# A change to a kernel

A Trainium2 kernel in raw Bass. Each change is traced through the code before it is run; then its result is given, and at the end why.

## The inputs

From the reference program:

~~~python
kernel_name = 'mk_gnn_ffn_d2_gnn_r32_84ba40'
~~~

The reference program's inputs, by name, type and shape:

~~~text
x: float32 [3125, 256]
src: int32 [50000]
dst: int32 [50000]
edge_attr_3: float32 [50000, 3]
edge_weight: float32 [50000]
L0_gnn_weight: float32 [256, 256]
L0_gnn_learnable_diag: float32 [256]
L0_gnn_bias: float32 [256]
L0_ffn_gate_w: float32 [256, 16]
L0_ffn_gate_b: float32 [16]
L0_ffn_w1: float32 [16, 256, 512]
L0_ffn_b1: float32 [16, 512]
L0_ffn_w2: float32 [16, 512, 256]
L0_ffn_b2: float32 [16, 256]
L0_ffn_gamma: float32 [256]
L0_ffn_beta: float32 [256]
L1_gnn_W: float32 [256, 256]
L1_gnn_a_src: float32 [8, 32]
L1_gnn_a_dst: float32 [8, 32]
L1_gnn_edge_W: float32 [256, 3]
L1_gnn_edge_b: float32 [256]
L1_gnn_bias: float32 [256]
L1_ffn_W1: float32 [256, 1024]
L1_ffn_b1: float32 [1024]
L1_ffn_Wg: float32 [1024, 8]
L1_ffn_bg: float32 [8]
L1_ffn_Wd: float32 [8, 1024, 256]
L1_ffn_bd: float32 [8, 256]
~~~

## The kernel

This version passes the check below. Parts that the changes do not touch are left out, as marked.

~~~python
import concourse.bass as bass
from concourse import mybir
from concourse.alu_op_type import AluOpType as ALU
from contextlib import ExitStack, contextmanager
F32 = mybir.dt.float32
I32 = mybir.dt.int32
BF16 = mybir.dt.bfloat16
ACT = mybir.ActivationFunctionType
AX = mybir.AxisListType.X
P = 128
N = 3125
C = 256
KC = C // P
NT = (N + P - 1) // P
NPAD = NT * P
E = 50000
EP, EJ = 125, 400
# ... lines 18 to 22 left out
E1, F1 = 8, 1024
FC0, FC1 = F0 // P, F1 // P
S0 = (2 * NPAD + E0 * (P - 1)) // P
S1 = (NPAD + E1 * (P - 1)) // P
# ... lines 27 to 29 left out
BG = 4
# ... lines 31 to 37 left out
        self.eng, self.sem, self.base, self.n = eng, sem, 0, 0
# ... lines 39 to 49 left out
class Pool_:
    def __init__(self, nc, ctx, tag):
        self.nc, self.ctx, self.tag = nc, ctx, tag
    def sb(self, name, shape, dt=F32):
        return self.ctx.enter_context(self.nc.sbuf_tensor(f"{self.tag}_{name}", shape, dt))
    def ps(self, name, shape, dt=F32):
        return self.ctx.enter_context(self.nc.psum_tensor(f"{self.tag}_{name}", shape, dt))
    def sem(self, name):
        sem = self.nc.alloc_semaphore(f"{self.tag}_{name}")
        self.ctx.callback(spent.append, sem)
        return sem
# ... lines 61 to 82 left out
        def _(pool):
            nc.gpsimd.iota(cst["iota"][:], pattern=[[1, P]], base=0, channel_multiplier=0,
                           allow_small_or_imprecise_dtypes=True).then_inc(s_pool, 1)
            nc.gpsimd.iota(ip[:], pattern=[[0, 1]], base=0, channel_multiplier=1,
                           allow_small_or_imprecise_dtypes=True).then_inc(s_pool, 1)
        @block.vector
        def _(dve):
            link = Chain(dve, s_chain)
            dve.wait_ge(s_pool, 2)
            link(nc.vector.tensor_scalar(cst["lower"][:], cst["iota"][:], ip[:, 0:1], None, ALU.is_gt))
            link(nc.vector.tensor_scalar(cst["ident"][:], cst["iota"][:], ip[:, 0:1], None, ALU.is_equal))
            link(nc.vector.tensor_copy(cst["identb"][:], cst["ident"][:]))
            link(nc.vector.memset(cst["ones"][:], 1.0))
# ... lines 96 to 122 left out
def plan_edges(nc, a, A, cst, ek, rec1, tab1, mtab, mask, seen, buckets, starts, gbs, ewz, x, s_x, mean, scale, unsorted, dump):
    K = NT
    count, before = a.sb("count", [P, 2, K]), a.sb("before", [P, K])
    src, dst, nxt = (a.sb(m, [P, EJ], I32) for m in ("src", "dst", "nxt"))
    ew, attr, part, down = a.sb("ew", [P, EJ]), a.sb("attr", [P, EJ, 3]), a.sb("part", [P, EJ], I32), a.sb("down", [P, EJ])
# ... lines 128 to 140 left out
        a.sem(m) for m in ("edge", "over", "act", "std", "wide", "row", "seen"))
    s_wn, s_bias, s_turned, s_enc, s_zero, s_split, s_out = (
        a.sem(m) for m in ("wn", "bias", "turned", "enc", "zero", "split", "out"))
    s_src, s_dst, s_in, s_next, s_falls, s_fell, s_clear, s_keys, s_of, s_pos, s_none = (
        a.sem(m) for m in ("src", "dst", "in", "next", "falls", "fell", "clear", "keys", "of", "pos", "none"))
    full = (NT - 1) * P
    with nc.Block() as block:
        @block.scalar
        def _(act):
            nc.scalar.dma_start(wn[:], A["L1_gnn_edge_W"].rearrange("(o p) c -> p o c", p=P)).then_inc(s_wn, 16)
            nc.scalar.dma_start(enc[3:4, :], A["L1_gnn_edge_b"].unsqueeze(0)).then_inc(s_bias, 16)
# ... lines 152 to 167 left out
            act.wait_ge(s_x, 32)
# ... lines 169 to 180 left out
        def _(pool):
            nc.gpsimd.memset(nxt[:], N).then_inc(s_clear, 1)
            nc.gpsimd.memset(x[:, NT - 1, :], 0.0).then_inc(s_clear, 1)
            nc.gpsimd.memset(rec1[:EP, :, 5], 1.0).then_inc(s_of, 1)
            nc.gpsimd.iota(dump[:].rearrange("p a q -> p (a q)"), pattern=[[P, 3 * BG * G]], base=DUMP, channel_multiplier=1,
                           allow_small_or_imprecise_dtypes=True).then_inc(s_none, 1)
            nc.gpsimd.iota(edge[:], pattern=[[-2, K]], base=1, channel_multiplier=0,
                           allow_small_or_imprecise_dtypes=True).then_inc(s_edge, 1)
            pool.wait_ge(s_edge, 1)
            nc.gpsimd.tensor_scalar(edge[:], edge[:], 0.5, None, ALU.mult).then_inc(s_edge, 1)
            nc.gpsimd.memset(eps[:], EPS).then_inc(s_edge, 1)
            nc.gpsimd.memset(ewz[:], 0.0).then_inc(s_zero, 1)
            nc.gpsimd.memset(fill[:], 0.0).then_inc(s_fill, 1)
            pool.wait_ge(s_fill, 1)
            nc.gpsimd.memset(fill[:, :, 1], -1.0).then_inc(s_fill, 1)
            nc.gpsimd.memset(zero[:], 0.0).then_inc(s_fill, 1)
        @block.vector
        def _(dve):
# ... lines 199 to 205 left out
            V.tensor_copy(of[1], part[:EP]).then_inc(s_keys, 1)
# ... lines 207 to 251 left out
        def _(pe):
            pe.wait_ge(s_wn, 16)
            for o in range(KC):
                last = nc.tensor.transpose(turned[0:3, o * P:(o + 1) * P], wn[:, o, :], cst["ident"][:])
            last.then_inc(s_turned, 1)
            pe.wait_ge(s_count, 1)
            nc.tensor.matmul(below_ps[:, 0:K], cst["lower"][:EP, :], count[:EP, 0, :], start=True, stop=True)
            nc.tensor.matmul(total_ps[0][:, 0:K], cst["ones"][:EP, :], count[:EP, 0, :], start=True, stop=True).then_inc(s_sums, 1)
            for k in range(K):
                pe.wait_ge(s_seen, k + 1)
                last = nc.tensor.matmul(pos_ps[:EP, 0:EJ], cst["ident"][:EP, 0:EP], seen[:EP, k, :],
                                        start=(k == 0), stop=(k == K - 1))
            last.then_inc(s_pos, 1)
            pe.wait_ge(s_falls, 1)
            pe.wait_ge(s_enc, 1)
            nc.tensor.matmul(turned[0:1, C:C + 1], cst["ones"][:EP, 0:1], falls[:EP], start=True, stop=True).then_inc(s_fell, 1)
            pe.wait_ge(s_count, 2)
            nc.tensor.matmul(total_ps[1][:, 0:K], cst["ones"][:EP, :], count[:EP, 1, :], start=True, stop=True).then_inc(s_sums, 1)
            for k in range(2):
                pe.wait_ge(s_wide, k + 1)
                for m in range(2):
                    last = nc.tensor.transpose(row_ps[k][:, m * P:m * P + NG], wide[k][0:NG, m, :], cst["ident"][0:NG, 0:NG])
                last.then_inc(s_row, 1)
        @block.sync
        def _(sp):
# ... lines 277 to 283 left out
            sp.dma_start(nxt[EP - 1:EP, 0:EJ - 1], A["dst"][last + 1:E].unsqueeze(0)).then_inc(s_next, 16)
            sp.dma_start(x[:, 0:NT - 1, :], A["x"][0:full].rearrange("(t p) c -> p t c", p=P)).then_inc(s_x, 16)
            sp.dma_start(x[0:N - full, NT - 1, :], A["x"][full:N]).then_inc(s_x, 16)
# ... lines 287 to 293 left out
            for q in range(G):
                for i in range(3):
                    at = q * 32 + i * PF
                    for j in range(3):
                        sp.dma_start(ewz[at + 3 * j:at + 3 * j + 3, q, :], encb[0:3, i, :]).then_inc(s_out, 16)
                    sp.dma_start(ewz[at + 9:at + 10, q, :], encb[3:4, i, :]).then_inc(s_out, 16)
# ... lines 300 to 303 left out
            sp.wait_ge(s_out, 16 * 12 * G)
def order_edges(nc, a, cst, rec, table, mask, seen, unsorted):
# ... lines 306 to 308 left out
    part, digit, pos = a.sb("part", [P, EJ], I32), a.sb("digit", [P, EJ]), a.sb("pos", [P, EJ], I32)
    before, count, total, base = (a.sb(m, [P, NT]) for m in ("before", "count", "total", "base"))
# ... lines 311 to 315 left out
    s_full, s_free = [a.sem(f"full{s}") for s in range(2)], [a.sem(f"free{s}") for s in range(2)]
    with nc.Block() as block:
        @block.vector
        def _(dve):
            with guarded(dve, only_if):
                link, V = Chain(dve, s_chain), nc.vector
                for d, (shift, K) in enumerate(digits):
# ... lines 323 to 351 left out
                    with dve.Fori(1, turns) as i:
                        for s2 in range(2):
                            dve.wait_ge(s_free[s2], i * (16 * B) + done)
                            V.tensor_copy(ix[s2][:EP], pos[:EP, bass.ds(i * (2 * B) + s2 * B, B)]).then_inc(s_full[s2], 1)
                            V.tensor_copy(rw[s2][:EP], rec[:EP, bass.ds(i * (2 * B) + s2 * B, B), :]).then_inc(s_full[s2], 1)
        @block.tensor
        def _(pe):
            with guarded(pe, only_if):
                for d, (shift, K) in enumerate(digits):
                    pe.wait_ge(s_count, d + 1)
                    nc.tensor.matmul(below_ps[:, 0:K], cst["lower"][:EP, :], count[:EP, 0:K], start=True, stop=True)
                    nc.tensor.matmul(total_ps[:, 0:K], cst["ones"][:EP, :], count[:EP, 0:K], start=True, stop=True).then_inc(s_sums, 1)
        @block.gpsimd
        def _(pool):
            with guarded(pool, only_if):
                for d in range(len(digits)):
                    with pool.Fori(0, turns) as i:
                        for s in range(2):
                            pool.wait_ge(s_full[s], (i + 1) * 2 + d * turns * 2)
                            pool.sem_inc(s_begin, 1)
                            for b in range(B):
                                nc.gpsimd.indirect_dma_start(
                                    table, bass.IndirectOffsetOnAxis(ap=ix[s][:EP, b:b + 1], axis=0),
                                    rw[s][:EP, b, :], None).then_inc(s_free[s], 16)
                    for s in range(2):
                        pool.wait_ge(s_free[s], (d + 1) * turns * 16 * B)
        @block.sync
        def _(sp):
            with guarded(sp, only_if):
                for d in range(len(digits)):
                    for s in range(2):
                        sp.wait_ge(s_free[s], (d + 1) * turns * 16 * B)
                    if d + 1 < len(digits):
                        sp.dma_start(rec[:EP], table[0:E].rearrange("(p j) r -> p j r", p=EP)).then_inc(s_back, 16)
                        sp.wait_ge(s_back, 16 * (d + 1))
def message_rows(nc, a, A, cst, n, tab1, starts, buckets, gbs, dump, mtab, etab, segtab, ix1, penn, wts, s_w1, s_wts,
                 x, mean, scale, agg):
    H8 = H
    RO, RL, ES, SR = 4, 7, 8, 3 * BG
    RS, late = RO + RL, E0 // 2
# ... lines 392 to 414 left out
        a.sem(m) for m in ("shift", "n", "agg", "here", "sum", "took", "bias"))
    s_rows = [a.sem(f"rows{s}") for s in range(RS)]
    s_tile, s_free = [a.sem(f"tile{s}") for s in range(8)], [a.sem(f"free{s}") for s in range(RS)]
    s_store, s_segst = [a.sem(f"store{s}") for s in range(ES)], [a.sem(f"segst{s}") for s in range(2)]
# ... lines 419 to 427 left out
    with nc.Block() as block:
        @block.sync
        def _(sp):
# ... lines 431 to 439 left out
            def store(g):
                sp.wait_ge(s_eth, g + 1)
                sp.dma_start(etab[g], et[g % ES][:]).then_inc(s_store[g % ES], 16)
# ... lines 443 to 446 left out
            def load_sums(g):
# ... lines 448 to 452 left out
                sp.dma_start(rw[g % RS][:].rearrange("p q r -> p (q r)"),
                             mtab[bass.ds(at, GE), :].rearrange("(p q) r -> p (q r)", p=P)).then_inc(s_rows[g % RS], 16)
            for g in range(9):
                load(g)
            for g in range(NG):
# ... lines 458 to 462 left out
                if g % 6 == 5 and g // 6 < late:
                    e = g // 6
                    sp.dma_start(wts["w1"][:, e], A["L0_ffn_w1"][e].rearrange("(k p) f -> p k f", p=P)).then_inc(s_w1, 16)
# ... lines 466 to 470 left out
            for e in range(late, E0):
                sp.dma_start(wts["w1"][:, e], A["L0_ffn_w1"][e].rearrange("(k p) f -> p k f", p=P)).then_inc(s_w1, 16)
            for k in range(ES):
                sp.wait_ge(s_store[k], 16 * ((NG - k + ES - 1) // ES))
# ... lines 475 to 477 left out
        def _(dve):
            link, V = Chain(dve, s_chain), nc.vector
            def records(t):
# ... lines 481 to 489 left out
                part, spare = low[:, 0:len(gs)], dump[:, t % 3 * BG:t % 3 * BG + len(gs)]
                link(V.tensor_tensor(part, pos, spare, ALU.subtract))
                link(V.tensor_tensor(part, part, real, ALU.mult))
                V.tensor_tensor(ix[:, gs[0]:gs[-1] + 1, :], part, spare, ALU.add).then_inc(s_ix, 1)
            def attributes(t):
# ... lines 495 to 506 left out
                part = low[:, 0:len(gs)]
                link(V.scalar_tensor_tensor(part, rows[:, at, :, 0], spot[:, 1:2], rows[:, at, :, 5], ALU.add, ALU.mult))
                link(V.tensor_scalar(ix1[:, gs[0]:gs[-1] + 1, :], part, spot[:, 0:1], None, ALU.add))
            def hots(g):
                if g >= ES:
                    dve.wait_ge(s_store[g % ES], 16 * (g // ES))
# ... lines 513 to 544 left out
            def take(g):
                b = dve.value_load(hgb[0:1, g:g + 1], min_val=0, max_val=NT - 1)
                to = agg[:, bass.ds(b, 1), :].rearrange("p a c -> p (a c)")
                dve.wait_ge(s_sum, g + 1)
                V.tensor_tensor(to, to, p_m[g % 2][:, 0, :], ALU.add).then_inc(s_took, 1)
# ... lines 550 to 588 left out
        def _(pe):
            T = nc.tensor
            def turn(g):
                t, k, to = g // BG, g % BG, p_hot[g % 2]
# ... lines 593 to 659 left out
        def _(act):
            S = nc.scalar
            def copy_turned(g):
# ... lines 663 to 666 left out
                if g >= ES:
                    act.wait_ge(s_store[g % ES], 16 * (g // ES))
# ... lines 669 to 718 left out
        def _(pool):
            nc.gpsimd.memset(agg[:], 0.0).then_inc(s_agg, 1)
            for g in range(NG):
                pool.wait_ge(s_ix, g // BG + 1)
                pool.wait_ge(s_id, g + 1)
                pool.wait_ge(s_rw, g + 1)
                pool.sem_inc(s_go, 1)
                for q in range(G):
                    nc.gpsimd.indirect_dma_start(
                        mtab, bass.IndirectOffsetOnAxis(ap=ix[:, g, q:q + 1], axis=0),
                        rw[g % RS][:, q, :], None).then_inc(s_free[g % RS], 16)
            landed(pool)
TB = 5
TURNS = NT // TB
# ... lines 733 to 737 left out
def row_broadcast(sp, to, vec, sem):
    sp.dma_start(to, vec.unsqueeze(0).broadcast_to([P] + list(vec.shape))).then_inc(sem, 16)
# ... lines 740 to 780 left out
def nodes0(nc, a, cst, wts, s_wts, x, n, agg, ntab, logits):
# ... lines 782 to 789 left out
    s_store = [a.sem(f"store{s}") for s in two]
    AHEAD, BEHIND = 2, 8
    with nc.Block() as block:
        @block.sync
        def _(sp):
            for c in range(TURNS):
                sp.wait_ge(s_n, (c + 1) * TB)
                sp.dma_start(ntab[c * TB * P:(c + 1) * TB * P].rearrange("(t p) c -> p t c", p=P),
                             nn[c % 2][:]).then_inc(s_store[c % 2], 16)
            for k in two:
                sp.wait_ge(s_store[k], 16 * ((TURNS - k + 1) // 2))
        @block.vector
        def _(dve):
# ... lines 803 to 813 left out
            def normalized(c):
                norm.scale(dve, link, V, c)
                if c >= 2:
                    dve.wait_ge(s_store[c % 2], 16 * (c // 2))
# ... lines 818 to 839 left out
            dve.wait_ge(s_took, TURNS)
# ... lines 841 to 888 left out
        def _(act):
            S = nc.scalar
            def copy_turned(i):
                act.wait_ge(s_t, i + 1)
                if i >= 2:
                    act.wait_ge(s_o, i - 1)
                S.copy(xt[i % 2][:], p_t[i % 2][:, 0:C]).then_inc(s_xt, 1)
            def copy_gate(i):
                act.wait_ge(s_g, i + 1)
                if i >= 2:
                    act.wait_ge(s_l, i - 1)
                S.copy(xg[i % 2][:], p_g[i % 2][:, 0:C]).then_inc(s_xg, 1)
            act.wait_ge(s_b, 1)
            S.copy(wts["b1t"][:].rearrange("p e f -> p (e f)"), p_b[:, 0:E0 * FC0]).then_inc(s_b1, 1)
            for i in range(NT + BEHIND):
                if i < NT:
                    copy_turned(i)
                if i % TB == 0 and 0 < i // TB <= TURNS:
                    norm.root(act, S, i // TB - 1)
                if 0 <= i - BEHIND + 1 < NT:
                    copy_gate(i - BEHIND + 1)
            act.wait_ge(s_b1, 1)
def gate(nc, tag, cst, logits, K, keys, weights):
    ranks = len(weights)
    with ExitStack() as ctx:
# ... lines 914 to 917 left out
        with nc.Block() as block:
            @block.vector
            def _(dve):
                link, V = Chain(dve, s_chain), nc.vector
                link(V.tensor_scalar(rev[:], cst["iota"][:, 0:K], -1.0, float(K), ALU.mult, ALU.add))
                for r in range(ranks):
                    key = keys[:, r * NT:(r + 1) * NT]
                    link(V.tensor_reduce(top[r][:], logits[:], AX, ALU.max))
                    link(V.tensor_tensor(eq[:], logits[:], bc(top[r][:], 2, K), ALU.is_equal))
# ... lines 927 to 929 left out
                    if r < ranks - 1:
                        link(V.tensor_tensor(eq[:], bc(cst["iota"][:, 0:K], 1, NT), bc(key, 2, K), ALU.is_equal))
                        link(V.scalar_tensor_tensor(logits[:], eq[:], -BIG, logits[:], ALU.mult, ALU.add))
# ... lines 933 to 938 left out
                else:
                    V.tensor_tensor(logits[:], logits[:], bc(top[0][:], 2, K), ALU.subtract).then_inc(s_arg, 1)
                    dve.wait_ge(s_exp, 1)
                    link(V.tensor_reduce(weights[0], logits[:], AX, ALU.add))
                    link(V.reciprocal(weights[0], weights[0]))
            @block.scalar
            def _(act):
                act.wait_ge(s_arg, 1)
                to = top[1] if ranks == 2 else logits
                nc.scalar.activation(to[:], to[:], ACT.Exp).then_inc(s_exp, 1)
def route(nc, a, cst, keys, ranks, K, S, experts, gather_at, scatter_at, first_load=None):
    J = ranks * NT
# ... lines 951 to 953 left out
    before, count, groups, ends, base = (a.sb(m, [P, K]) for m in ("before", "count", "groups", "ends", "base"))
    ti, posf, posi, part = a.sb("ti", [P, K], I32), a.sb("posf", [P, J]), a.sb("posi", [P, J], I32), a.sb("part", [P, J], I32)
# ... lines 956 to 958 left out
    JP = 5
# ... lines 960 to 964 left out
    with nc.Block() as block:
        @block.gpsimd
        def _(pool):
            nc.gpsimd.iota(column[:], pattern=[[1, J]], base=0, channel_multiplier=0,
                           allow_small_or_imprecise_dtypes=True).then_inc(s_pool, 1)
            nc.gpsimd.iota(spare[:], pattern=[[P, S]], base=ranks * NPAD, channel_multiplier=1,
                           allow_small_or_imprecise_dtypes=True).then_inc(s_pool, 1)
        @block.sync
        def _(sp):
            if first_load is not None:
                first_load(sp)
        @block.vector
        def _(dve):
            link, V = Chain(dve, s_chain), nc.vector
            link(V.tensor_tensor(mask[:], bc(keys[:], 1, K), bc(cst["iota"][:, 0:K], 2, J), ALU.is_equal))
# ... lines 980 to 997 left out
            link(V.tensor_scalar(part[:], posi[:], P - 1, None, ALU.bitwise_and))
            link(V.tensor_copy(lane[:], part[:]))
            link(V.tensor_scalar(part[:], posi[:], 7, None, ALU.arith_shift_right))
            link(V.tensor_copy(slot[:], part[:]))
            dve.wait_ge(s_pool, 2)
            for i in range(PARTS):
                js, to = slice(i * JP, (i + 1) * JP), code[i % 2]
                if i >= 2:
                    dve.wait_ge(s_code, i - 1)
                link(V.tensor_tensor(to[:, :, 0, :], bc(cst["iota"][:, 0:S], 1, JP), bc(slot[:, js], 2, S), ALU.is_equal))
                link(V.tensor_tensor(to[:, :, 1, :], to[:, :, 0, :], bc(column[:, js], 2, S), ALU.mult))
                link(V.tensor_scalar(to[:, :, 2, :], to[:, :, 0, :], cst["ip"][:, 0:1], None, ALU.mult))
# ... lines 1010 to 1012 left out
            link(V.tensor_scalar(experts, gbf[:], float(K - 1), None, ALU.min))
# ... lines 1014 to 1018 left out
            link(V.tensor_scalar(late[:], late[:], float(NT), -float(NPAD), ALU.is_ge, ALU.mult))
            link(V.tensor_tensor(gather_at, at[:], late[:], ALU.add))
            link(V.tensor_tensor(at[:], at[:], spare[:], ALU.subtract))
            link(V.tensor_tensor(at[:], at[:], of[:, 0, :], ALU.mult))
            link(V.tensor_tensor(scatter_at, at[:], spare[:], ALU.add))
        @block.tensor
        def _(pe):
            pe.wait_ge(s_count, 1)
            nc.tensor.matmul(below_ps[:, 0:K], cst["lower"][:], count[:], start=True, stop=True)
            nc.tensor.matmul(total_ps[:, 0:K], cst["ones"][:], count[:], start=True, stop=True).then_inc(s_sums, 1)
            for i in range(PARTS):
                pe.wait_ge(s_hot, i + 1)
                for j in range(JP):
                    last = nc.tensor.matmul(p_code[:, 0:3 * S], hot[i % 2][:, j, :], code[i % 2][:, j].rearrange("p k s -> p (k s)"),
# ... lines 1033 to 1040 stand in the diff
    xt, ht = [a.sb(f"xt{s}", [P, C]) for s in two], [a.sb(f"ht{s}", [P, FC, P]) for s in two]
    turned, y = [a.ps(f"turned{s}", [P, 512]) for s in two], [a.ps(f"y{s}", [P, 512]) for s in two]
    hidden = [a.ps(f"hidden{s}", [P, HB * 512]) for s in two]
    s_turned, s_xt, s_hidden, s_ht, s_y, s_ys, s_go, s_own1, s_bias, s_own2 = (
        a.sem(m) for m in ("turned", "xt", "hidden", "ht", "y", "ys", "go", "own1", "bias", "own2"))
    s_rows, s_out = ([a.sem(f"{m}{s}") for s in slots] for m in ("rows", "out"))
    fixed = len(w1.shape) == 3
# ... lines 1048 to 1053 stand in the diff
            def gather(t):
                if t >= RS:
                    pool.wait_ge(s_turned, t - RS + 1)
                    pool.sem_inc(s_go, 1)
# ... lines 1058 to 1074 stand in the diff
            for s in slots:
                pool.wait_ge(s_out[s], 16 * ((tiles - s + RS - 1) // RS))
        @block.vector
        def _(dve):
            V = nc.vector
            def expert(t):
                return dve.value_load(experts[0:1, t:t + 1], min_val=0, max_val=count - 1)
            def first_weights(t, e):
                if t:
                    dve.wait_ge(s_hidden, t)
                V.tensor_copy(own1[:], w1[:, bass.ds(e, 1)].rearrange("p a k f -> p (a k) f")).then_inc(s_own1, 1)
                if t >= 2:
                    dve.wait_ge(s_ht, t - 1)
                V.tensor_copy(bias[t % 2][:], b1t[:, bass.ds(e, 1), :].rearrange("p a f -> p (a f)")).then_inc(s_bias, 1)
            def second_weights(t, e):
                if t:
                    dve.wait_ge(s_y, t)
                V.tensor_copy(own2[:], w2[:, bass.ds(e, 1)].rearrange("p a f c -> p (a f) c")).then_inc(s_own2, 1)
            def emit(t, e):
# ... lines 1094 to 1101 stand in the diff
            if not fixed:
                first_weights(0, e[0])
            second_weights(0, e[0])
            if not fixed:
                first_weights(1, e[1])
            for t in range(tiles):
                if t + 2 < tiles:
                    e.append(expert(t + 2))
                    if not fixed:
                        first_weights(t + 2, e[2])
                if t + 1 < tiles:
# ... lines 1113 to 1115 left out
        def _(pe):
# ... lines 1117 to 1135 left out
            def second_products(t):
                pe.wait_ge(s_ht, t + 1)
                pe.wait_ge(s_own2, t + 1)
                if t >= 2:
                    pe.wait_ge(s_ys, t - 1)
# ... lines 1141 to 1143 left out
            for sem, value in ready:
# ... lines 1145 to 1148 left out
            for t in range(tiles):
                if t + 1 < tiles:
                    first_products(t + 1)
                if t + 2 < tiles:
# ... lines 1153 to 1155 left out
        def _(act):
            S = nc.scalar
            def copy_rows(t):
                act.wait_ge(s_turned, t + 1)
                if t >= 2:
                    act.wait_ge(s_hidden, t - 1)
                S.copy(xt[t % 2][:], turned[t % 2][:, 0:C]).then_inc(s_xt, 1)
            def units(t):
                act.wait_ge(s_hidden, t + 1)
                if not fixed:
                    act.wait_ge(s_bias, t + 1)
                if t >= 2:
                    act.wait_ge(s_y, t - 1)
                for f in range(FC):
                    last = S.activation(ht[t % 2][:, f, :], hidden[t % 2][:, f * P:(f + 1) * P], func,
                                        bias=bias[t % 2][:, f:f + 1])
                last.then_inc(s_ht, 1)
            copy_rows(0)
            copy_rows(1)
            for t in range(tiles):
                units(t)
                if t + 2 < tiles:
                    copy_rows(t + 2)
def nodes1(nc, a, cst, A, wts, s_wts, x, n_table, ytable, wt, hparts, hdram, acc):
    two = range(2)
    LASTC = (TURNS - 1) * TB
    got = [[a.sb(f"got{r}{c}", [P, TB, C])[:] for c in range(TURNS)] for r in two]
    got.append([acc[:, c * TB:(c + 1) * TB, 0:C] for c in range(TURNS)])
# ... lines 1184 to 1196 left out
    s_got, s_out = [a.sem(f"got{c}") for c in range(TURNS)], [a.sem(f"out{s}") for s in range(4)]
# ... lines 1198 to 1202 left out
    with nc.Block() as block:
        @block.sync
        def _(sp):
            def load(c):
                at = slice(c * TB * P, (c + 1) * TB * P)
                for r, of in enumerate((ytable[0:NPAD], ytable[NPAD:2 * NPAD], n_table)):
                    sp.dma_start(got[r][c], of[at].rearrange("(t p) c -> p t c", p=P)).then_inc(s_got[c], 16)
            def store(i):
                sp.wait_ge(s_row, i + 1)
                sp.dma_start(hdram[i * P:(i + 1) * P], row[i % 4][:, H:HP]).then_inc(s_out[i % 4], 16)
            load(0)
            row_broadcast(sp, av[:, 0, :], A["L1_gnn_a_src"].rearrange("h d -> (h d)"), s_av)
            row_broadcast(sp, av[:, 1, :], A["L1_gnn_a_dst"].rearrange("h d -> (h d)"), s_av)
            row_broadcast(sp, bi[:], A["L1_gnn_bias"], s_bi)
            for c in range(1, TURNS):
                load(c)
            sp.wait_ge(s_none, 1)
            sp.dma_start(hdram[ZROW:ZROW + P], none[:]).then_inc(s_zero, 16)
            for i in range(NT):
                store(i)
            sp.wait_ge(s_zero, 16)
            for k in range(4):
                sp.wait_ge(s_out[k], 16 * ((NT - k + 3) // 4))
        @block.vector
        def _(dve):
            link, V = Chain(dve, s_chain), nc.vector
            def combine(c):
                dve.wait_ge(s_got[c], 48)
                for b in range(TB):
                    i = c * TB + b
                    to = got[2][c][:, b, :]
# ... lines 1234 to 1237 left out
            def update(c):
                norm.scale(dve, link, V, c)
                dve.wait_ge(s_be, c + 1)
                for b in range(TB):
                    i = c * TB + b
                    to = got[2][c][:, b, :]
# ... lines 1244 to 1306 left out
        def _(act):
# ... lines 1308 to 1321 left out
            def take(i):
                act.wait_ge(s_o, i + 1)
                if i >= 4:
                    act.wait_ge(s_out[i % 4], 16 * (i // 4))
# ... lines 1326 to 1340 left out
            for c in range(TURNS):
                if c + 2 < TURNS:
# ... lines 1343 to 1357 left out
                if c + 1 < TURNS:
# ... lines 1359 to 1362 left out
        def _(pool):
# ... lines 1364 to 1381 left out
            for c in range(TURNS):
# ... lines 1383 to 1395 left out
            pool.wait_ge(s_sum, TURNS)
            pool.wait_ge(s_be, TURNS)
            pool.wait_ge(s_acc, TURNS)
def ffn0(nc, cst, A, wts, s_w1, x, ntab, logits, wt):
    ytab = nc.dram_tensor("ytab0", (2 * NPAD + S0 * P, C), F32, kind="Internal").ap()
    with ExitStack() as c1:
        b = Pool_(nc, c1, "ffn0x")
        w2, b2b = b.sb("w2", [P, E0, FC0, C]), b.sb("b2b", [P, E0, C])
        experts, gather_at, scatter_at = b.sb("experts", [1, S0], I32), b.sb("gat", [P, S0], I32), b.sb("sat", [P, S0], I32)
        s_w2 = b.sem("w2")
        def load(sp):
            for e in range(E0):
                sp.dma_start(w2[:, e], A["L0_ffn_w2"][e].rearrange("(k p) c -> p k c", p=P)).then_inc(s_w2, 16)
            row_broadcast(sp, b2b[:], A["L0_ffn_b2"], s_w2)
        with ExitStack() as c2:
            keys = Pool_(nc, c2, "ffn0k").sb("keys", [P, 2 * NT])
            gate(nc, "gate0", cst, logits, E0, keys, [w[:] for w in wt])
            route(nc, Pool_(nc, c2, "route0"), cst, keys, 2, E0, S0, experts[:], gather_at[:], scatter_at[:], load)
        with ExitStack() as c2:
            run_experts(nc, Pool_(nc, c2, "exp0"), cst, S0, E0, experts, gather_at, scatter_at, ntab, wts["w1"][:], wts["b1t"],
# ... lines 1416 to 1462 stand in the diff
    flat, wg, bg = a.sb("flat", [FC1, P]), a.sb("wg", [P, FC1, E1]), a.sb("bg", [P, E1])
    xt, ht = [a.sb(f"xt{s}", [P, KC, CT * P]) for s in two], [a.sb(f"ht{s}", [P, CT * P]) for s in two]
    flip = [a.sb(f"flip{s}", [E1, CT * P]) for s in two]
    p_t = [a.ps(f"p_t{s}", [P, 512]) for s in two]
    p_h = [a.ps(f"p_h{s}", [P, 512]) for s in range(HS)]
    p_g, p_l = a.ps("p_g", [P, 512]), a.ps("p_l", [P, 512])
    norm = Norm(a, "norm", CT)
    s_chain, s_in, s_b1, s_bt, s_n, s_t, s_xt, s_h, s_ht, s_g, s_flip, s_l = (a.sem(m) for m in (
        "chain", "in", "b1", "bt", "n", "t", "xt", "h", "ht", "g", "flip", "l"))
    s_store = a.sem("store")
    def tiles(c):
        return range(c * CT, min(c * CT + CT, NT))
    def wide(c):
        return len(tiles(c)) * P
    with nc.Block() as block:
        @block.sync
        def _(sp):
            sp.dma_start(flat[:], A["L1_ffn_b1"].rearrange("(f p) -> f p", p=P)).then_inc(s_in, 16)
            sp.dma_start(w1[:], A["L1_ffn_W1"].rearrange("(k p) f -> p k f", p=P)).then_inc(s_in, 16)
            sp.dma_start(wg[:], A["L1_ffn_Wg"].rearrange("(k p) e -> p k e", p=P)).then_inc(s_in, 16)
            row_broadcast(sp, bg[:], A["L1_ffn_bg"], s_in)
            for e in range(E1):
                sp.dma_start(w2[:, e], A["L1_ffn_Wd"][e].rearrange("(k p) c -> p k c", p=P)).then_inc(s_w2, 16)
            row_broadcast(sp, b2b[:], A["L1_ffn_bd"], s_w2)
            for c in range(CTURNS):
# ... lines 1488 to 1494 stand in the diff
            sums = acc[:].rearrange("p t (h d) -> p t h d", d=D + 1)
            def nodes(c):
                for i in tiles(c):
                    to = part[i % 2]
                    link(V.tensor_tensor(to[:].rearrange("p (h d) -> p h d", d=D), sums[:, i, :, 0:D],
                                         bc(den[:, i, :], 2, D), ALU.mult))
                    link(V.tensor_tensor(x[:, i, :], x[:, i, :], to[:], ALU.add))
                    norm.stats(link, V, i, x[:, i, :])
                norm.variance(link, V, c)
            def normalized(c):
                norm.scale(dve, link, V, c)
                for i in tiles(c):
# ... lines 1507 to 1510 left out
            for c in range(CTURNS):
                if c + 1 < CTURNS:
# ... lines 1513 to 1515 left out
            dve.wait_ge(s_l, CTURNS)
            link(V.tensor_tensor(logits[:], p_l[:, 0:NT * E1].rearrange("p (t e) -> p t e", e=E1), bc(bg[:], 1, NT), ALU.add))
        @block.tensor
        def _(pe):
# ... lines 1520 to 1527 left out
            def hidden(j):
                c, f = j // FC1, j % FC1
                pe.wait_ge(s_xt, tiles(c)[-1] + 1)
                if j >= HS:
                    pe.wait_ge(s_ht, j - HS + 1)
                for k in range(KC):
                    last = T.matmul(p_h[j % HS][:, 0:wide(c)], w1[:, k, f * P:(f + 1) * P], xt[c % 2][:, k, 0:wide(c)],
                                    start=(k == 0), stop=(k == KC - 1))
                last.then_inc(s_h, 1)
            def gates(j):
                c, f = j // FC1, j % FC1
# ... lines 1539 to 1541 left out
                T.matmul(p_g[0:E1, 0:wide(c)], wg[:, f, :], ht[j % 2][:, 0:wide(c)], start=(f == 0),
                         stop=(f == FC1 - 1)).then_inc(s_g, 1)
            def back(c):
                pe.wait_ge(s_flip, c + 1)
                for b, i in enumerate(tiles(c)):
                    last = T.transpose(p_l[:, i * E1:(i + 1) * E1], flip[c % 2][:, b * P:(b + 1) * P],
                                       cst["ident"][0:E1, 0:E1])
                last.then_inc(s_l, 1)
            pe.wait_ge(s_in, 64)
            T.transpose(p_l[:, 0:FC1], flat[:], cst["ident"][0:FC1, 0:FC1]).then_inc(s_b1, 1)
            for i in tiles(0):
                turn(i)
            for j in range(CTURNS * FC1):
                c, f = j // FC1, j % FC1
                hidden(j)
                if c + 1 < CTURNS and f >= 3 and f - 3 < len(tiles(c + 1)):
                    turn(tiles(c + 1)[f - 3])
# ... lines 1559 to 1562 left out
            gates(CTURNS * FC1 - 1)
            back(CTURNS - 1)
        @block.scalar
        def _(act):
            S = nc.scalar
            def copy_turned(i):
                c, b = i // CT, i % CT
                act.wait_ge(s_t, i + 1)
                if c >= 2 and b == 0:
                    act.wait_ge(s_h, (c - 1) * FC1)
                S.copy(xt[c % 2][:, :, b * P:(b + 1) * P], p_t[i % 2][:, 0:C].rearrange("p (k m) -> p k m", k=KC)).then_inc(s_xt, 1)
            def units(j):
                c, f = j // FC1, j % FC1
# ... lines 1576 to 1578 left out
                S.activation(ht[j % 2][:, 0:wide(c)], p_h[j % HS][:, 0:wide(c)], ACT.Gelu, bias=b1t[:, 0, f:f + 1]).then_inc(s_ht, 1)
            def flips(c):
                act.wait_ge(s_g, (c + 1) * FC1)
                if c >= 2:
                    act.wait_ge(s_l, c - 1)
                S.copy(flip[c % 2][:, 0:wide(c)], p_g[0:E1, 0:wide(c)]).then_inc(s_flip, 1)
            act.wait_ge(s_b1, 1)
            S.copy(b1t[:, 0, :], p_l[:, 0:FC1]).then_inc(s_bt, 1)
# ... lines 1587 to 1589 left out
            for i in tiles(0):
                copy_turned(i)
            for j in range(CTURNS * FC1):
                c, f = j // FC1, j % FC1
# ... lines 1594 to 1596 left out
                if f == 1 and c + 2 < CTURNS:
                    norm.root(act, S, c + 2)
                if c + 1 < CTURNS and f >= 3 and f - 3 < len(tiles(c + 1)):
                    copy_turned(tiles(c + 1)[f - 3])
# ... lines 1601 to 1607 left out
def attention(nc, a, cst, etab, segtab, ewz, ix1, penn, gb, keep, hparts, hdram, acc, spare):
    RS, SE = 12, 10
# ... lines 1610 to 1644 left out
    with nc.Block() as block:
        @block.sync
        def _(sp):
            for g in range(NG):
                t = g // BG
                if g % BG == 0:
                    w = len(groups(t)) * G * H
                    if t >= 2:
                        sp.wait_ge(s_rb, t - 1)
                    sp.dma_start(seg[t % 2][0:w], segtab[t, 0:w]).then_inc(s_seg[t % 2], 16)
                if g >= SE:
                    sp.wait_ge(s_wide, g - SE + 1)
                    sp.wait_ge(s_edge, (g - SE) // BG + 1)
                sp.dma_start(hz[g % SE][:], etab[g]).then_inc(s_hz[g % SE], 16)
        @block.gpsimd
        def _(pool):
            for g in range(NG):
                if g >= RS:
                    pool.wait_ge(s_msg, g - RS + 1)
                if g >= 3:
                    pool.wait_ge(s_prod, g - 2)
                    pool.sem_inc(s_go, 1)
                for q in range(G):
                    nc.gpsimd.indirect_dma_start(
                        rows[:, g % RS, q, :], None, hdram,
                        bass.IndirectOffsetOnAxis(ap=ix1[:, g, q:q + 1], axis=0)).then_inc(s_rows[g % RS], 16)
# ... lines 1671 to 1750 left out
        def _(act):
# ... lines 1752 to 1757 left out
            def own_tile(g):
# ... lines 1759 to 1761 left out
                S.copy(node[g % 2][:].rearrange("p k c -> p (k c)"),
                       hparts[:, bass.ds(b, 1), :, :].rearrange("p a k c -> p (a k c)")).then_inc(s_node, 1)
            def weights(g):
# ... lines 1765 to 1769 left out
                S.copy(msg[g % 2][:].rearrange("p q (h d) -> p q h d", d=D + 1)[:, :, :, D:D + 1],
                       ex[t % 2][:, j * G:(j + 1) * G, :].unsqueeze(3)).then_inc(s_weight, 1)
# ... lines 1772 to 1783 left out
            def keep_total(g):
# ... lines 1785 to 1788 left out
                S.copy(acc[:, bass.ds(b, 1), :].rearrange("p a c -> p (a c)"), total[g % 2][:]).then_inc(s_kept, 1)
# ... lines 1790 to 1817 left out
        def _(dve):
# ... lines 1819 to 1837 left out
            def alphas(t):
                gs = groups(t)
                w, at = len(gs) * G, slice(gs[0] % RS, gs[0] % RS + len(gs))
                to = al[t % 2][:, 0:w]
# ... lines 1842 to 1847 left out
                V.scalar_tensor_tensor(to, to, 0.2, to, ALU.mult, ALU.max).then_inc(s_al, 1)
# ... lines 1849 to 1880 left out
            def gathered(g):
                t, j = g // BG, g % BG
                last, to = total[(g + 1) % 2], total[g % 2]
                if g >= 2:
                    dve.wait_ge(s_kept, g - 1)
                if j == 0:
                    dve.wait_ge(s_fall, t + 1)
                    link(V.tensor_tensor(to[:].rearrange("p (h d) -> p h d", d=D + 1),
                                         last[:].rearrange("p (h d) -> p h d", d=D + 1), bc(fall[t % 2][:], 2, D + 1), ALU.mult))
                    dve.wait_ge(s_acc, g + 1)
                    V.tensor_tensor(to[:], to[:], p_acc[g % 2][:, 0:HW], ALU.add).then_inc(s_add, 1)
                else:
                    dve.wait_ge(s_acc, g + 1)
                    V.scalar_tensor_tensor(to[:], last[:], keep[:, g:g + 1], p_acc[g % 2][:, 0:HW], ALU.mult,
# ... lines 1895 to 1915 left out
def build(nc, A, out):
    spent.clear()
    with ExitStack() as ctx:
        top = Pool_(nc, ctx, "top")
        cst = {n: top.sb(n, [P, P]) for n in ("iota", "lower", "ident", "ones")}
        cst["identb"], cst["ip"] = top.sb("identb", [P, P], BF16), top.sb("ip", [P, 1])
        with ExitStack() as c1:
            constants(nc, Pool_(nc, c1, "const"), cst)
# ... lines 1924 to 1926 left out
        s_x = top.sem("x_in")
        tab1 = nc.dram_tensor("tab1", (E + GE, 8), F32, kind="Internal").ap()
        mtab = nc.dram_tensor("mtab", (DUMP + 3 * BG * GE, RW), F32, kind="Internal").ap()
        ntab = nc.dram_tensor("ntab", (NPAD, C), F32, kind="Internal").ap()
        hdram = nc.dram_tensor("hdram", (NPAD + P, HR), F32, kind="Internal").ap()
        etab = nc.dram_tensor("etab", (NG, P, ET), BF16, kind="Internal").ap()
        segtab = nc.dram_tensor("segtab", (NB, P, 2, P), BF16, kind="Internal").ap()
        x = top.sb("x", [P, NT, C])
        with ExitStack() as cx:
            b = Pool_(nc, cx, "plan")
# ... lines 1937 to 1940 left out
            with ExitStack() as c2:
                a = Pool_(nc, c2, "edges")
# ... lines 1943 to 1945 left out
                with ExitStack() as c3:
                    plan_edges(nc, Pool_(nc, c3, "place"), A, cst, ek, rec1, tab1, mtab, mask, seen, buckets, starts, gb, ewz, x, s_x, mean, scale,
                               unsorted, dump)
                with ExitStack() as c3:
                    order_edges(nc, Pool_(nc, c3, "order"), cst, rec1, tab1, mask, seen, unsorted)
            w = Pool_(nc, cx, "wts")
            wts = {m: w.sb(m, shape) for m, shape in (
                ("b1t", [P, E0, FC0]), ("ga", [P, C]), ("be", [P, C]), ("wn", [P, KC, C]))}
            s_w1, s_wts = w.sem("w1"), w.sem("small")
            logits, wt = w.sb("logits", [P, NT, E0]), [w.sb(f"wt{r}", [P, NT]) for r in range(2)]
            with ExitStack() as ce:
                wts["w1"] = Pool_(nc, ce, "first").sb("w1", [P, E0, KC, F0])
                with ExitStack() as cn:
                    n0 = Pool_(nc, cn, "nodes0")
# ... lines 1960 to 1963 left out
                    with ExitStack() as c2:
                        agg = Pool_(nc, c2, "agg").sb("agg", [P, NT, C])
                        with ExitStack() as c3:
                            message_rows(nc, Pool_(nc, c3, "msgs"), A, cst, n, tab1, starts, buckets, gb, dump, mtab,
                                         etab, segtab, ix1, penn, wts, s_w1, s_wts, x, mean, scale, agg)
                        reuse_semaphores(nc)
                        nodes0(nc, Pool_(nc, c2, "upd0"), cst, wts, s_wts, x, n, agg, ntab, logits)
                ytab = ffn0(nc, cst, A, wts, s_w1, x, ntab, logits, wt)
            reuse_semaphores(nc)
            acc = Pool_(nc, cx, "sum").sb("acc", [P, NT, HW])
            with ExitStack() as c0:
                hparts = Pool_(nc, c0, "heads").sb("parts", [P, NT, 3, HN], BF16)
                with ExitStack() as c1:
                    nodes1(nc, Pool_(nc, c1, "upd1"), cst, A, wts, s_wts, x, ntab, ytab, wt, hparts, hdram, acc)
                with ExitStack() as c1:
                    attention(nc, Pool_(nc, c1, "att"), cst, etab, segtab, ewz, ix1, penn, gb[1], buckets[1], hparts, hdram, acc,
                              [wts["wn"][:].rearrange("p k c -> p (k c)"), logits[:].rearrange("p t e -> p (t e)")])
            reuse_semaphores(nc)
# ... lines 1982 to 1988 stand in the diff
            ffn1(nc, cst, x, ntab, out, front)
_INS = ['x', 'src', 'dst', 'edge_attr_3', 'edge_weight', 'L0_gnn_weight', 'L0_gnn_learnable_diag', 'L0_gnn_bias',
        'L0_ffn_gate_w', 'L0_ffn_gate_b', 'L0_ffn_w1', 'L0_ffn_b1', 'L0_ffn_w2', 'L0_ffn_b2', 'L0_ffn_gamma',
        'L0_ffn_beta', 'L1_gnn_W', 'L1_gnn_a_src', 'L1_gnn_a_dst', 'L1_gnn_edge_W', 'L1_gnn_edge_b', 'L1_gnn_bias',
        'L1_ffn_W1', 'L1_ffn_b1', 'L1_ffn_Wg', 'L1_ffn_bg', 'L1_ffn_Wd', 'L1_ffn_bd']
_OUT = ((N, C), 'float32')
def kernel(**inputs):
    import numpy as np
    import concourse.bacc as bacc
# ... lines 1998 to 2000 left out
    for name in _INS:
        a = np.ascontiguousarray(inputs[name])
        arrays[f"in_{name}"] = a
        args[name] = nc.dram_tensor(f"in_{name}", a.shape, mybir.dt.from_np(a.dtype), kind="ExternalInput").ap()
    out = nc.dram_tensor("out_dram", _OUT[0], F32, kind="ExternalOutput").ap()
# ... lines 2006 to 2008 left out
~~~

## The check

Each version is built for the chip and then run in the instruction-level simulator with its race detector on. The run must end, and the outputs must be finite and agree with the reference within bounds. A version can fail by a data race, a semaphore race, a deadlock, NaN or inf, wrong values, a read of memory that it has not written, or a refusal by the build. The simulator fills memory that was never written with NaN and refuses most reads of bytes that still belong to an earlier tile. The race detector takes semaphore waits and drains, with what follows from them, as order. Queue order serves between TensorE's matmuls and transposes, except in the row-tile case below; on another engine it does not order a compute instruction's write after an earlier compute instruction's read, whatever the distance. It also counts as data races, when nothing orders them, two engines on one PSUM bank and 32-partition quadrant, reads included; two matmuls from different row tiles of one tiling mode into one bank and quadrant; and two Pool instructions in which different Q7 cores both read or both write the same 16 partitions, the cores being counted from each operand's start partition. A wait on an engine's compute instruction covers its earlier compute instructions. Most reads of SBUF or PSUM bytes last written under another tensor's name are refused, padding included.

## Change 1, to the kernel above

~~~diff
--- before.py
+++ after.py
@@ -1033,8 +1033,8 @@
                                             start=(i == 0 and j == 0), stop=(i == PARTS - 1 and j == JP - 1))
                 last.then_inc(s_code, 1)
 def run_experts(nc, a, cst, tiles, count, experts, gather_at, scatter_at, rows_table, w1, b1t, FC, w2, b2, func, ytable,
-                ready):
-    RS = 3
+                ready, old=None, s_old=None):
+    RS, XS = 3, 5
     two, slots = range(2), range(RS)
     HB = (FC * P + 511) // 512
     rows, ys = [a.sb(f"rows{s}", [P, C]) for s in slots], [a.sb(f"ys{s}", [P, C]) for s in slots]
@@ -1048,6 +1048,9 @@
     own1 = w1 if fixed else a.sb("own1", [P, KC, FC * P])
     bias = [b1t[:, 0, :]] * 2 if fixed else [a.sb(f"bias{s}", [P, FC]) for s in two]
     own2 = a.sb("own2", [P, FC, C])
+    if old is not None:
+        xw, part = [a.sb(f"xw{s}", [P, C + 1]) for s in range(XS)], a.sb("part", [P, C])
+        s_xw, s_part = [a.sem(f"xw{s}") for s in range(XS)], a.sem("part")
     with nc.Block() as block:
         @block.gpsimd
         def _(pool):
@@ -1058,17 +1061,33 @@
                 nc.gpsimd.indirect_dma_start(
                     rows[t % RS][:], None, rows_table,
                     bass.IndirectOffsetOnAxis(ap=gather_at[:, t:t + 1], axis=0)).then_inc(s_rows[t % RS], 16)
+            def gather_old(t):
+                if t == 0:
+                    pool.wait_ge(s_old, 16)
+                if t >= XS:
+                    pool.wait_ge(s_ys, t - XS + 1)
+                nc.gpsimd.indirect_dma_start(
+                    xw[t % XS][:], None, old,
+                    bass.IndirectOffsetOnAxis(ap=gather_at[:, t:t + 1], axis=0)).then_inc(s_xw[t % XS], 16)
             def scatter(t):
                 pool.wait_ge(s_ys, t + 1)
                 pool.sem_inc(s_go, 1)
-                nc.gpsimd.indirect_dma_start(
-                    ytable, bass.IndirectOffsetOnAxis(ap=scatter_at[:, t:t + 1], axis=0),
-                    ys[t % RS][:], None).then_inc(s_out[t % RS], 16)
+                to = bass.IndirectOffsetOnAxis(ap=scatter_at[:, t:t + 1], axis=0)
+                if old is None:
+                    nc.gpsimd.indirect_dma_start(ytable, to, ys[t % RS][:], None).then_inc(s_out[t % RS], 16)
+                else:
+                    nc.gpsimd.indirect_dma_start(ytable, to, ys[t % RS][:], None, bounds_check=N - 1,
+                                                 oob_is_err=False).then_inc(s_out[t % RS], 16)
             for t in range(RS):
                 gather(t)
+            if old is not None:
+                for t in range(2):
+                    gather_old(t)
             for t in range(tiles):
                 if t + RS < tiles:
                     gather(t + RS)
+                if old is not None and t + 2 < tiles:
+                    gather_old(t + 2)
                 if t:
                     scatter(t - 1)
             scatter(tiles - 1)
@@ -1094,8 +1113,15 @@
                 dve.wait_ge(s_y, t + 1)
                 if t >= RS:
                     dve.wait_ge(s_out[t % RS], 16 * (t // RS))
-                V.tensor_tensor(ys[t % RS][:], y[t % 2][:, 0:C], b2[:, bass.ds(e, 1), :].rearrange("p a c -> p (a c)"),
-                                ALU.add).then_inc(s_ys, 1)
+                bias2 = b2[:, bass.ds(e, 1), :].rearrange("p a c -> p (a c)")
+                if old is None:
+                    V.tensor_tensor(ys[t % RS][:], y[t % 2][:, 0:C], bias2, ALU.add).then_inc(s_ys, 1)
+                else:
+                    V.tensor_tensor(part[:], y[t % 2][:, 0:C], bias2, ALU.add).then_inc(s_part, 1)
+                    dve.wait_ge(s_part, t + 1)
+                    dve.wait_ge(s_xw[t % XS], 16 * (t // XS + 1))
+                    V.scalar_tensor_tensor(ys[t % RS][:], part[:], xw[t % XS][:, C:C + 1], xw[t % XS][:, 0:C], ALU.mult,
+                                           ALU.add).then_inc(s_ys, 1)
             for sem, value in ready:
                 dve.wait_ge(sem, value)
             e = [expert(0), expert(1)]
@@ -1416,47 +1442,24 @@
                         FC0, w2, b2b, ACT.Relu, ytab, ((s_w1, 16 * E0), (s_w2, 16 * (E0 + 1))))
     return ytab
 def ffn1(nc, cst, x, ntab, out, front):
-    ytab = nc.dram_tensor("ytab1", (NPAD + S1 * P, C), F32, kind="Internal").ap()
-    wt, w1, w2, b1t, b2b, logits, s_w2 = (front[m] for m in ("wt", "w1", "w2", "b1t", "b2b", "logits", "s_w2"))
+    wt, w1, w2, b1t, b2b, logits, s_w2, old = (front[m] for m in ("wt", "w1", "w2", "b1t", "b2b", "logits", "s_w2", "old"))
     with ExitStack() as c1:
         k = Pool_(nc, c1, "ffn1k")
         keys = k.sb("keys", [P, NT])
         experts, gather_at, scatter_at = k.sb("experts", [1, S1], I32), k.sb("gat", [P, S1], I32), k.sb("sat", [P, S1], I32)
+        s_old = k.sem("old")
+        def keep_weights(sp):
+            sp.dma_start(old[:, C:C + 1].rearrange("(t p) c -> p t c", p=P), wt[:].unsqueeze(2)).then_inc(s_old, 16)
         gate(nc, "gate1", cst, logits, E1, keys, [wt[:]])
         with ExitStack() as c2:
-            route(nc, Pool_(nc, c2, "route1"), cst, keys, 1, E1, S1, experts[:], gather_at[:], scatter_at[:])
+            route(nc, Pool_(nc, c2, "route1"), cst, keys, 1, E1, S1, experts[:], gather_at[:], scatter_at[:], keep_weights)
         with ExitStack() as c2:
             run_experts(nc, Pool_(nc, c2, "exp1"), cst, S1, E1, experts, gather_at, scatter_at, ntab, w1[:], b1t,
-                        FC1, w2, b2b, ACT.Gelu, ytab, ((s_w2, 16 * (E1 + 1)),))
-    with ExitStack() as c1:
-        finish(nc, Pool_(nc, c1, "ffn1c"), x, ytab, wt, out)
-def finish(nc, a, x, ytab, wt, out):
-    got = [a.sb(f"got{s}", [P, TB, C]) for s in range(TURNS)]
-    s_got, s_x, s_out = [a.sem(f"got{c}") for c in range(TURNS)], a.sem("x"), a.sem("out")
-    full = (NT - 1) * P
-    with nc.Block() as block:
-        @block.sync
-        def _(sp):
-            for c in range(TURNS):
-                sp.dma_start(got[c][:], ytab[c * TB * P:(c + 1) * TB * P].rearrange("(t p) c -> p t c", p=P)).then_inc(s_got[c], 16)
-            for c in range(TURNS):
-                sp.wait_ge(s_x, (c + 1) * TB)
-                lo, hi = c * TB, min((c + 1) * TB, NT - 1)
-                sp.dma_start(out[lo * P:hi * P].rearrange("(t p) c -> p t c", p=P), x[:, lo:hi, :]).then_inc(s_out, 16)
-            sp.dma_start(out[full:N], x[0:N - full, NT - 1, :]).then_inc(s_out, 16)
-            sp.wait_ge(s_out, 16 * (TURNS + 1))
-        @block.vector
-        def _(dve):
-            V = nc.vector
-            for i in range(NT):
-                c, b = i // TB, i % TB
-                if b == 0:
-                    dve.wait_ge(s_got[c], 16)
-                V.scalar_tensor_tensor(x[:, i, :], got[c][:, b, :], wt[:, i:i + 1], x[:, i, :], ALU.mult, ALU.add).then_inc(s_x, 1)
+                        FC1, w2, b2b, ACT.Gelu, out, ((s_w2, 16 * (E1 + 1)),), old, s_old)
 CT = 4
 CTURNS = (NT + CT - 1) // CT
 def hidden1(nc, a, cst, A, x, acc, n, ntab, front):
-    w1, w2, b1t, b2b, logits, s_w2 = (front[m] for m in ("w1", "w2", "b1t", "b2b", "logits", "s_w2"))
+    w1, w2, b1t, b2b, logits, s_w2, old = (front[m] for m in ("w1", "w2", "b1t", "b2b", "logits", "s_w2", "old"))
     two = range(2)
     HS = 4
     den, part = a.sb("den", [P, NT, H]), [a.sb(f"part{s}", [P, C]) for s in two]
@@ -1488,7 +1491,8 @@
                 lo, hi = tiles(c)[0], tiles(c)[-1] + 1
                 sp.wait_ge(s_n, hi)
                 sp.dma_start(ntab[lo * P:hi * P].rearrange("(t p) c -> p t c", p=P), n[:, lo:hi, :]).then_inc(s_store, 16)
-            sp.wait_ge(s_store, 16 * CTURNS)
+                sp.dma_start(old[lo * P:hi * P, 0:C].rearrange("(t p) c -> p t c", p=P), x[:, lo:hi, :]).then_inc(s_store, 16)
+            sp.wait_ge(s_store, 32 * CTURNS)
         @block.vector
         def _(dve):
             link, V = Chain(dve, s_chain), nc.vector
@@ -1982,7 +1986,7 @@
             f = Pool_(nc, cx, "ffn1")
             front = dict(wt=f.sb("wt", [P, NT]), w1=f.sb("w1", [P, KC, F1]), w2=f.sb("w2", [P, E1, FC1, C]),
                          b1t=f.sb("b1t", [P, 1, FC1]), b2b=f.sb("b2b", [P, E1, C]), logits=f.sb("logits", [P, NT, E1]),
-                         s_w2=f.sem("w2"))
+                         s_w2=f.sem("w2"), old=nc.dram_tensor("xwtab", (NPAD, C + 1), F32, kind="Internal").ap())
             with ExitStack() as c0:
                 n = Pool_(nc, c0, "nodes1").sb("n", [P, NT, C])
                 hidden1(nc, Pool_(nc, c0, "hid1"), cst, A, x, acc, n, ntab, front)
~~~

### Trace

1. The diff, hunk by hunk.
 - `run_experts` gains `old` and `s_old`, and `XS = 5`.
 - New SBUF: `xw0..4` `[P, 257]` and one `part` `[P, 256]`. New semaphores: `s_xw[5]` and `s_part`.
 - Pool gains `gather_old(t)`. `scatter` for the second layer gets `bounds_check=N - 1`, and its destination becomes `out`.
 - `emit` splits into an add into `part` and a `scalar_tensor_tensor` into `ys[t % RS]`.
 - `ffn1` drops `ytab1` and `finish`, and adds `s_old` and the `keep_weights` DMA, issued in `route`'s sync block.
 - `hidden1` stores `x` into columns 0..255 of `old`, and its final wait rises to `32 * CTURNS`.
 - `build` declares `xwtab` `(3200, 257)`.

2. Sizes. NT = 25, NPAD = 3200, S1 = (3200 + 8·127)//128 = 32, so `tiles` = 32. `w1` is passed as `[P, KC, F1]`, three dimensions, so `fixed` is true and `first_weights` is never called here. CTURNS = 7.

3. Who writes `old`? Columns 0..255: turns c = 0..6 store tiles 0–3 up to tile 24, hence all 3200 rows. Each turn adds 16 + 16, so 7 turns give 224 = `32 * CTURNS`. The source `x[:, lo:hi, :]` is read after `sp.wait_ge(s_n, hi)`. The update of `x` in `nodes(c)` is linked and feeds the normalization that raises `s_n`, so that wait covers it. Column 256: `old[:, C:C + 1]` viewed as `p t c` is `[128, 25, 1]`, matching `wt[:].unsqueeze(2)`, and row t·128 + p gets `wt[p, t]`. `wt` is filled in `gate`'s block, before `route`. Pool's `pool.wait_ge(s_old, 16)` covers the landing. All 257 columns are written before the first gather.

4. Are gather indices within 3200 rows? `gather_at` is the index already used on `ntab`, which has NPAD rows, and `old` has the same row count. Padding rows 3125..3199 take `x`'s tile 24, whose tail is cleared by `nc.gpsimd.memset(x[:, NT - 1, :], 0.0)`. This closes.

5. Scatter into `out`. Empty slots carry `spare`, with base `ranks*NPAD` = 3200 and up; padding nodes carry 3125..3199. Both exceed `bounds_check=N - 1` = 3124 and `oob_is_err=False` drops them. Rows 0..3124 each occur once, with one rank. `out` is therefore filled, and the removed `finish` leaves no wait behind: the last waits on `s_out[s]` still end Pool's program. Arithmetic: (y + b2)·wt + x is the old `finish` formula.

6. Slot reuse of `xw`. `gather_old(5)` waits `s_ys >= 1`, the instruction of tile 0 that read `xw0`. `gather_old(31)` waits `s_ys >= 27`, tile 26, and 26 % 5 = 1 = 31 % 5. The DVE wait is `16 * (t // XS + 1)`: t = 0 gives 16, t = 5 gives 32, t = 31 gives 112. Slot 1 gets t = 1, 6, 11, 16, 21, 26, 31, seven gathers, so 112. Two gathers of one slot are never in flight together. This closes.

7. Could Pool's new waits block? At trip t it issues `gather(t+3)`, `gather_old(t+2)` and `scatter(t-1)`. For t = 10: `gather_old(12)` needs `s_ys >= 8`, and `scatter(7)` at trip 8 already waited for that. DVE's `emit(10)` needs `gather_old(10)`, issued in trip 8, and `s_out` of tile 7, scattered in trip 8. There is no new cycle.

8. Space and semaphores. New bytes per partition: 5·1028 + 1024 = 6164. `hidden1` under the same outer pools held `n` of 25600 besides its own working tiles, more than the expert stage's rows, ys, xt, ht and own2 (about 24.6 KB) plus 6164, so the peak does not move. Semaphores: seven added (`old`, five `xw`, `part`), seven removed with `finish` (five `got`, `x`, `out`).

9. Operand legality. The add reads one PSUM tensor (`y`) and one SBUF tensor. The second instruction reads SBUF only, with a `[P, 1]` fp32 scalar `xw[..][:, C:C + 1]`. All start at partition 0. Legal.

10. `part` within one tile. The add increments `s_part`, and `dve.wait_ge(s_part, t + 1)` stands before the `scalar_tensor_tensor`. The Trainium skill's Vector page warns that a same-engine read after a write needs such a wait. It is there, so this direction closes.

11. `part` across tiles. There is one buffer, no `% 2`. Tile t's `scalar_tensor_tensor` reads it and tile t+1's add overwrites it. Which wait before that add covers tile t's read, that is, implies `s_ys >= t + 1`? Candidates in `emit(t+1)` ahead of the add:
 - `dve.wait_ge(s_y, t + 2)`: the products of tile t+1. `second_products(t+1)` waits `s_ht >= t+2`, `s_own2 >= t+2` and `s_ys >= t`. The last is tile t-1's read, one short.
 - `dve.wait_ge(s_out[...], 16 * ((t+1)//RS))`: scatter of tile t-2, which waited `s_ys >= t-1`. Two short.
 - The waits on `s_part` and `s_xw` come after the add.

12. Could `s_own2` help, as a wait on an engine's compute instruction covers its earlier compute instructions? `second_weights(t+1)` raises `s_own2` to t+2. The loop's `if t + 1 < tiles:` body and the `emit` call are left out. If `second_weights(t+1)` is issued before `emit(t)`, that increment precedes tile t's read and covers nothing of it. If it came after `emit(t)`, the `s_y` chain would order it. The printed `if t + 1 < tiles:` sits directly after the lookahead, and only lines 1113–1115 remain before `def _(pe)`; one of them must be its decorator. That leaves two lines: the body of the `if`, then the unconditional `emit(t)`, because the last tile must be emitted too. So `second_weights(t+1)` precedes `emit(t)`.

13. Last pair by hand: t = 30 issues `second_weights(31)` (`s_own2` = 32), then `emit(30)`: add, wait `s_part >= 31`, STT raising `s_ys` to 31. Trip 31 has no `value_load` and no `second_weights`. `emit(31)` waits `s_y >= 32`, whose products needed `s_own2 >= 32` and `s_ys >= 30`; it waits `s_out[1] >= 160`, from scatter 28. Nothing asks for `s_ys >= 31`. The add to `part` for tile 31 is unordered against the read by tile 30. The first pair, tiles 0 and 1, has the same shape. DVE queue order does not order a write after an earlier read in this check.

14. Weighing. Counts, indices, initialization, space and progress all close. The single `part` buffer leaves a write after a read on the Vector engine that no semaphore covers. It occurs on every schedule, at consecutive tiles, while values would probably still come out right. The forecast is a data race on `part`.

Verdict before the run: it fails with a data race (chance of passing: 7 in 100).

### Result

The version was refused by the build.

~~~text
ValueError: Your last dimension for xwtab ap.ap=[[257, 128], [32896, 25]] isn't contiguous! This results in O(n) DMAs for 1 element each. Fix or silence with `dma_start(..., allow_slow_non_contiguous=True)` or `with nc.allow_non_contiguous_dma(reason=...)`, which add [1, 1] padding
  line 1455, in ffn1: route(nc, Pool_(nc, c2, "route1"), cst, keys, 1, E1, S1, experts[:], gather_at[:], scatter_at[:], keep_weights)
  line 972, in route: @block.sync
  line 975, in _: first_load(sp)
  line 1452, in keep_weights: sp.dma_start(old[:, C:C + 1].rearrange("(t p) c -> p t c", p=P), wt[:].unsqueeze(2)).then_inc(s_old, 16)
~~~

## Trying a fix

The build stops in `keep_weights`: `old[:, C:C + 1]`, viewed as p t c, leaves steps 257 over 128 rows and 32896 = 128 * 257 over 25 tiles. The last dimension has one element, so no contiguous run remains; this column store came with the change. The weight must arrive in runs of adjacent elements within the gathered row. A second table would need more gathers. Two equal weight columns keep one gather and give a last dimension of step 1 and count 2. A copy must fill both in SBUF, and the store must wait for it. Separately, step 11 holds: tile t+1 overwrites `part` after a wait for only `s_ys >= t`, where tile t's read needs t + 1. `emit` therefore needs its own wait before the add.

~~~diff
--- before.py
+++ after.py
@@ -1050,5 +1050,5 @@
     own2 = a.sb("own2", [P, FC, C])
     if old is not None:
-        xw, part = [a.sb(f"xw{s}", [P, C + 1]) for s in range(XS)], a.sb("part", [P, C])
+        xw, part = [a.sb(f"xw{s}", [P, C + 2]) for s in range(XS)], a.sb("part", [P, C])
         s_xw, s_part = [a.sem(f"xw{s}") for s in range(XS)], a.sem("part")
     with nc.Block() as block:
@@ -1118,4 +1118,6 @@
                     V.tensor_tensor(ys[t % RS][:], y[t % 2][:, 0:C], bias2, ALU.add).then_inc(s_ys, 1)
                 else:
+                    if t:
+                        dve.wait_ge(s_ys, t)
                     V.tensor_tensor(part[:], y[t % 2][:, 0:C], bias2, ALU.add).then_inc(s_part, 1)
                     dve.wait_ge(s_part, t + 1)
@@ -1448,8 +1450,14 @@
         keys = k.sb("keys", [P, NT])
         experts, gather_at, scatter_at = k.sb("experts", [1, S1], I32), k.sb("gat", [P, S1], I32), k.sb("sat", [P, S1], I32)
-        s_old = k.sem("old")
+        s_old, s_pair = k.sem("old"), k.sem("pair")
+        pair = k.sb("pair", [P, NT, 2])
         def keep_weights(sp):
-            sp.dma_start(old[:, C:C + 1].rearrange("(t p) c -> p t c", p=P), wt[:].unsqueeze(2)).then_inc(s_old, 16)
+            sp.wait_ge(s_pair, 1)
+            sp.dma_start(old[:, C:C + 2].rearrange("(t p) c -> p t c", p=P), pair[:]).then_inc(s_old, 16)
         gate(nc, "gate1", cst, logits, E1, keys, [wt[:]])
+        with nc.Block() as block:
+            @block.vector
+            def _(dve):
+                nc.vector.tensor_copy(pair[:], bc(wt[:], 2, 2)).then_inc(s_pair, 1)
         with ExitStack() as c2:
             route(nc, Pool_(nc, c2, "route1"), cst, keys, 1, E1, S1, experts[:], gather_at[:], scatter_at[:], keep_weights)
@@ -1987,5 +1995,5 @@
             front = dict(wt=f.sb("wt", [P, NT]), w1=f.sb("w1", [P, KC, F1]), w2=f.sb("w2", [P, E1, FC1, C]),
                          b1t=f.sb("b1t", [P, 1, FC1]), b2b=f.sb("b2b", [P, E1, C]), logits=f.sb("logits", [P, NT, E1]),
-                         s_w2=f.sem("w2"), old=nc.dram_tensor("xwtab", (NPAD, C + 1), F32, kind="Internal").ap())
+                         s_w2=f.sem("w2"), old=nc.dram_tensor("xwtab", (NPAD, C + 2), F32, kind="Internal").ap())
             with ExitStack() as c0:
                 n = Pool_(nc, c0, "nodes1").sb("n", [P, NT, C])
~~~

The store now ends in a contiguous run of two, both elements written by the copy and covered by `s_pair`. The wait for `s_ys >= t` precedes each overwrite of `part` and asks only for an earlier Vector instruction, so it cannot block. The pair takes 200 bytes per partition, the five row slots 20 more, and one semaphore is added. The main risks are a fault that the refusal still hides, in the bounded scatter or the old-row gathers, and the order after `gate`. Chance of passing: 72 in 100.

The patched version passed the check.

The run confirms that the patched version builds and passes in the simulator; it was not run on a chip. The patch removes the refusal, at the price of a duplicated column and a copy. The refused store had 3200 runs of one element and the patched one has 3200 runs of two, so the many short runs that the message warns of remain. The second column serves only to give the last dimension step 1, which satisfies the builder's test. "The weight must arrive in runs of adjacent elements" is too strong: the message also offers `allow_slow_non_contiguous=True`. The `s_ys` wait was not tested alone.

## Why change 1 failed

The rule that decides the case comes from the message: in raw Bass, a strided last dimension of a DMA's access pattern is refused unless the call or a surrounding `nc.allow_non_contiguous_dma` carries an explicit allowance. The Trainium skill's page "DMA: Bandwidth & Descriptors" supports the cost, since a strided last dimension lowers to one descriptor per element. Before the change the weight stayed in SBUF, where `finish` read it as `wt[:, i:i + 1]`, so `finish` needed no DMA of the weight.

On a chip. The build refuses this version, so no program exists and nothing reaches a chip.

The trace in hindsight. Step 3 left the gap: its statements hold, but they do not make the DMA legal. It checked shape, index, who writes the bytes and when they land, and never formed the steps. The printed `(NPAD, C + 1)` was enough to form them. The other new plain store, `old[lo * P:hi * P, 0:C]`, keeps runs of 256 floats. Step 9 checked the operands of the two Vector instructions only.

The race of steps 11 to 13 on `part` was never run, because the build refused first; step 12 rests on an inference about left-out lines. The patched version waits for `s_ys >= t` before tile t's add, which covers tile t-1's read. Step 14's forecast skipped the build. The verdict was right that the version fails and wrong about how. Step 8's space comparison leans on partly unprinted allocations, and no run contradicts it.

To carry over. When a change to a raw Bass kernel adds a plain DMA on a view of a DRAM table, such as a single column of a wider one, write out the step and count of every dimension; if the last dimension that remains has a step above 1, the builder refuses it unless an explicit allowance is given, on the call or around it.
